# A change to a kernel

A Trainium2 kernel in Tile for eight cores. Each change is traced through the code before it is run; then its result is given, and at the end why.

## The inputs

From the reference program:

~~~python
kernel_name = 'mk_adj_preln_d4_adj_r2_6950bc'
~~~

The reference program's inputs, by name, type and shape, before any split over the cores:

~~~text
x: bfloat16 [3327, 64]
adj: bfloat16 [3327, 3327]
L0_gnn_W: bfloat16 [128, 64]
L0_gnn_b: bfloat16 [64]
L1_gnn_t: bfloat16 [1]
L1_gnn_B: bfloat16 [64, 64]
L1_gnn_W1: bfloat16 [65, 128]
L1_gnn_b1: bfloat16 [128]
L1_gnn_W2: bfloat16 [128, 64]
L1_gnn_b2: bfloat16 [64]
L2_gnn_weight: bfloat16 [64, 64]
L2_gnn_bias: bfloat16 [64]
L3_gnn_weight: bfloat16 [64, 64]
L3_gnn_bias: bfloat16 [64]
~~~

## The kernel

This version passes the check below. Parts that the changes do not touch are left out, as marked.

~~~python
import math
from contextlib import nullcontext
from concourse import mybir
import concourse.bass as bass
AF = mybir.ActivationFunctionType
ALU = mybir.AluOpType
AX = mybir.AxisListType
BF = mybir.dt.bfloat16
F32 = mybir.dt.float32
I16 = mybir.dt.int16
N = 3327
D = 64
R = 416
NT = 26
HOLE = 2912
EPS = 1e-5
TWO_T = 2.0 * math.atanh(1.0 - 1e-5)
BIG = float(2 ** 32)
KG = 72
TB = (2, 3, 0, 1)
def input_shard_spec():
    return {}
def kernel(tc, ins, outs):
# ... lines 24 to 27 left out
    with (
        tc.tile_pool(name="const", bufs=1) as cp,
        tc.tile_pool(name="keep", bufs=1) as kp,
        tc.tile_pool(name="work", bufs=2) as wp,
        tc.tile_pool(name="small", bufs=1) as sp,
        tc.tile_pool(name="psb", bufs=2, space=bass.MemoryType.PSUM) as pbig,
        tc.tile_pool(name="ps1", bufs=2, space=bass.MemoryType.PSUM) as pone,
        tc.tile_pool(name="pss", bufs=1, space=bass.MemoryType.PSUM) as psm,
    ):
        def big(dt=F32):
            w = 512 if dt == F32 else 1024
            return pbig.tile([128, 2, w], dt, name="big" + ("f" if dt == F32 else "h"), tag="big")
        def one():
            return pone.tile([128, 512], F32, name="one", tag="one")
        def acc():
            return [psm.tile([128, 512], F32, name="acc%d" % b, tag="acc%d" % b) for b in range(2)]
        def sm(shape, name, dt=F32):
            return sp.tile(shape, dt, name=name)
        pid = nc.sync.partition_id()
        row0 = nc.s_assert_within(pid * R - ((pid + 1) >> 3), 0, N - R,
                                  skip_runtime_bounds_check_because="pid is 0..7: the start is 416 pid, and 2911 for 7")
        row0 = nc.sync.snap(row0)
        piv = nc.vector.partition_id()
# ... lines 51 to 53 left out
        xloc = kp.tile([128, 4, D], BF, name="xloc")
        nc.sync.dma_start(out=xloc[:, 0:3, :], in_=x[bass.ds(row0, 384), :].rearrange("(t p) c -> p t c", p=128))
        nc.sync.dma_start(out=xloc[:, 3, :], in_=x[bass.ds(row0 + 384, 32), :].unsqueeze(0).to_broadcast([4, 32, 64]))
        slab = kp.tile([128, 4, 3328], BF, name="slab", tag="slab")
# ... lines 58 to 69 left out
        def load(name, src, shape, eng, keep=False):
            t = cp.tile(shape, BF, name=name)
            i = eng.dma_start(out=t[:], in_=src)
            if keep:
                tc.keep_in_program_order(i)
            return t
        W0 = ins["L0_gnn_W"]
        wab = cp.tile([64, 129], BF, name="wab")
# ... lines 78 to 87 left out
        w2 = load("w2", ins["L1_gnn_W2"][:, :], [128, 64], early)
        ident = cp.tile([128, 128], BF, name="ident")
        nc.gpsimd.memset(ident[:], 0.0)
        nc.gpsimd.affine_select(out=ident[:], in_=ident[:], compare_op=ALU.not_equal, fill=1.0, base=0,
                                pattern=[[-1, 128]], channel_multiplier=1)
        zt = cp.tile([128, 512], BF, name="zt")
        nc.vector.memset(zt[:], 0.0)
        epst = cp.tile([128, 1], F32, name="epst")
        nc.vector.memset(epst[:], EPS)
        sel = cp.tile([128, 4], BF, name="sel")
        nc.gpsimd.memset(sel[:], 1.0)
        nc.gpsimd.affine_select(out=sel[:], in_=sel[:], compare_op=ALU.is_ge, fill=0.0, base=0,
                                pattern=[[-32, 4]], channel_multiplier=1)
        nc.gpsimd.affine_select(out=sel[:], in_=sel[:], compare_op=ALU.is_ge, fill=0.0, base=31,
                                pattern=[[32, 4]], channel_multiplier=-1)
        blk = cp.tile([128, 1], F32, name="blk")
        nc.vector.tensor_copy(blk[:], sel[:, bass.ds(kb, 1)])
        h0 = kp.tile([128, 4, 66], BF, name="h0")
# ... lines 106 to 108 left out
        blk4 = cp.tile([128, 4], F32, name="blk4")
        nc.vector.memset(blk4[:], 1.0)
        nc.vector.tensor_copy(blk4[:, 3:4], blk[:])
        id4 = cp.tile([128, 32], BF, name="id4")
# ... lines 113 to 115 left out
        phalf = cp.tile([128, 4], F32, name="phalf")
        nc.gpsimd.memset(phalf[:], 0.5)
        wb65 = cp.tile([65, 65], F32, name="wb65")
        nc.gpsimd.memset(wb65[:], 0.0)
        nc.gpsimd.memset(wb65[64:65, 64:65], 1.0)
        nc.gpsimd.tensor_copy(wb65[0:64, 0:64], wab[:, 64:128])
        def warm(n, lhsT, rhs, ps):
            m, w = lhsT.shape[-1], rhs.shape[-1]
            for _ in range(n):
                nc.tensor.matmul(ps[0][0:m, 0:w], lhsT, rhs, start=True, stop=True)
        def bc(ap, n):
            return ap.unsqueeze(2).to_broadcast([128, n, D])
        def bt4(ap):
            return ap.unsqueeze(1).to_broadcast([128, 4, D])
        def own(T, t):
            if isinstance(T, list):
                return T[t // 2][:, 128 * (t % 2):128 * (t % 2) + 128]
            return T[:, 128 * t:128 * t + 128]
        def rep4(ap, K):
            return ap.unsqueeze(1).to_broadcast([K, 4, 32])
        def quad(ap):
            return ap.rearrange("c (k i) -> c k i", k=4)
        def sumsq(xc, ss, tag, split=(0, 1)):
            for t in TB:
                j = sp.tile([128, D], F32, name="junk%s%d" % (tag, t), tag="junk%d" % t)
                if t in split:
                    nc.vector.scalar_tensor_tensor(j[:], xc[:, t, :], 1.0, xc[:, t, :], ALU.mult, ALU.mult,
                                                   accum_out=ss[:, t:t + 1])
                else:
                    nc.scalar.activation(j[:], xc[:, t, :], AF.Square, accum_out=ss[:, t:t + 1])
        def rstd(xc, tag, split=(0, 1)):
            ss = sm([128, 4], "ss" + tag)
            sumsq(xc, ss, tag, split)
            rs = sm([128, 4], "rs" + tag)
            nc.scalar.activation(rs[:], ss[:], AF.Abs_reciprocal_sqrt, bias=epst[:], scale=1.0 / D)
            return rs
        def relu_scale(h, xc, rs):
            for t in TB:
                if t == 2:
                    nc.scalar.activation(h[:, t, :], xc[:, t, :], AF.Relu, scale=rs[:, t:t + 1])
                else:
                    nc.vector.tensor_scalar(h[:, t, :], xc[:, t, :], 0.0, rs[:, t:t + 1], ALU.max, ALU.mult)
        def mask_last(xc):
            nc.vector.tensor_scalar(xc[:, 3, :], xc[:, 3, :], blk[:, 0:1], None, ALU.mult)
        def transpose_own(h, K, f32=False):
            ps = [one(), one()]
            for t in range(3):
                o = (t % 2) * 128
                nc.tensor.matmul(ps[t // 2][0:K, o:o + 128], h[:, t, 0:K], (identf if f32 else ident)[:],
                                 start=True, stop=True)
            nc.tensor.matmul(ps[1][0:K, 128:160], h[:, 3, 0:K], (id4f if f32 else id4)[:], start=True, stop=True)
            return ps
        def evac_T(hT, ps, K, a, b):
            a(hT[:, 0:256], ps[0][0:K, 0:256])
            b(hT[:, 256:384], ps[1][0:K, 0:128])
            b(quad(hT[:, 384:512]), rep4(ps[1][0:K, 128:160], K))
        def gather(dst, src):
            with tc.collective(replica_groups=groups, shared_outs=[dst], sems=1) as cc:
                (recv,) = cc.sems
                cc.remote_dma_broadcast_einops(dst, src, remote_sem=recv, repeat="R p f -> S p R f")
                cc.wait_inc(recv, 16, acquire=[dst])
        def tcols(SG, K, j):
            if j < 24:
                return SG[0:K, j // 3, 128 * (j % 3):128 * (j % 3) + 128]
            return SGp[0:K, j - 24, :]
        def packed(g, K, name, eng):
            pk = kp.tile([128, 2, K], BF, name=name)
            s = [g[:, k:8:4, 3, 0:K] for k in range(4)]
            eng.tensor_tensor(pk[:], s[0], s[1], ALU.add)
            eng.tensor_tensor(pk[:], pk[:], s[2], ALU.add)
            eng.tensor_tensor(pk[:], pk[:], s[3], ALU.add)
            return pk
        def feat(g, pk, K, j):
            return g[:, j // 3, j % 3, 0:K] if j < 24 else pk[:, j - 24, 0:K]
        HALVES = ((0, 256), (256, R))
        def agg_mm(ps, M, lhsT, rhs, start, stop):
            for b, (lo, hi) in enumerate(HALVES):
                i = nc.tensor.matmul(ps[b][0:M, 0:hi - lo], lhsT, rhs[:, lo:hi], start=start, stop=stop)
            return i
        def evac_agg(ps, M, tag):
            aT = [sp.tile([M, 256], F32, name="aT%s%d" % (tag, b), tag="aT%d" % b) for b in range(2)]
            nc.scalar.copy(aT[0][:], ps[0][0:M, 0:256])
            nc.vector.tensor_copy(aT[1][:, 0:128], ps[1][0:M, 0:128])
            nc.vector.tensor_copy(quad(aT[1][:, 128:256]), rep4(ps[1][0:M, 128:160], M))
            return aT
        def aggregate(g, pk, wT, M):
            ps = acc()
            for j in range(NT):
                i = agg_mm(ps, M, feat(g, pk, M, j), wT[:, j, :], j == 0, j == NT - 1)
            return ps, i
        nc.scalar.preload_act_table(AF.Abs_reciprocal_sqrt)
        warm(10, ident[:], zt[:], acc())
        x0 = kp.tile([128, 4, D], F32, name="x0")
        nc.gpsimd.tensor_copy(x0[:], xloc[:])
        s = sm([128, 4], "s0")
        nc.vector.tensor_reduce(s[:], xloc[:], axis=AX.X, op=ALU.add)
        nm = sm([128, 4], "nm0")
        nc.vector.tensor_scalar(nm[:], s[:], -1.0 / D, None, ALU.mult)
        x0c = kp.tile([128, 4, D], F32, name="x0c")
        nc.vector.tensor_tensor(x0c[:], xloc[:], bc(nm[:], 4), ALU.add)
# ... lines 216 to 225 left out
        wl2 = load("wl2", ins["L2_gnn_weight"][:, :], [64, 64], nc.sync, True)
        bl2 = load("bl2", ins["L2_gnn_bias"][:].partition_broadcast(128), [128, 64], nc.sync, True)
        wl3 = load("wl3", ins["L3_gnn_weight"][:, :], [64, 64], nc.sync, True)
        bl3 = load("bl3", ins["L3_gnn_bias"][:].partition_broadcast(128), [128, 64], nc.sync, True)
        g0 = kp.tile([128, 8, 4, 66], BF, name="g0")
        gather(g0[:].rearrange("p r t c -> p r (t c)"), h0[:].rearrange("p t c -> p (t c)"))
        ps = transpose_own(h0, 64)
        hT0 = kp.tile([64, 512], BF, name="hT0")
        evac_T(hT0, ps, 64, nc.scalar.copy, nc.vector.tensor_copy)
        ps = big()
        for t in range(4):
            nc.tensor.matmul(ps[:, 0, t * 64:(t + 1) * 64], own(hT0[:], t), wab[:, 0:64], start=True, stop=True)
        A0 = kp.tile([128, 4, D], F32, name="A0")
# ... lines 239 to 241 left out
        btb = cp.tile([64, 64], BF, name="btb")
        nc.vector.tensor_copy(btb[:], bt_ps[0:64, 0, 0:64])
        btf = cp.tile([64, 64], F32, name="btf")
        nc.vector.tensor_copy(btf[:], btb[:])
        bts = cp.tile([64, 1], F32, name="bts")
        nc.vector.tensor_reduce(bts[:], btf[:], axis=AX.X, op=ALU.add)
        nc.vector.tensor_scalar(bts[:], bts[:], -1.0 / D, None, ALU.mult)
        btc = cp.tile([64, 64], F32, name="btc")
        nc.vector.tensor_scalar(btc[:], btf[:], bts[:, 0:1], None, ALU.add)
        pk0 = packed(g0, 65, "pk0", nc.gpsimd)
        spk = kp.tile([128, 2, 4, 128], BF, name="spk")
        for q in range(2):
            for t in range(4):
                nc.gpsimd.tensor_copy(quad(spk[:, q, t, :]),
                                      slab[:, t, :].rearrange("p (r s) -> p r s", s=R)[:, 4 * q:4 * q + 4, 384:416])
        adjT = kp.tile([128, NT, R], BF, name="adjT")
        aps = acc()
        agg_mm(aps, 65, h0[:, 0, 0:65], zt, True, False)
        for t in range(4):
            o = (t % 2) * 128
            nc.tensor.matmul(aps[t // 2][0:65, o:o + (128 if t < 3 else 32)], h0[:, t, 0:65],
                             (ident if t < 3 else id4)[:], start=False, stop=False)
        def adj_T(out_ps, j):
            for t in range(4):
                if j < 24:
                    c0 = R * (j // 3) + 128 * (j % 3)
                    src = slab[:, t, c0:c0 + 128]
                else:
                    src = spk[:, j - 24, t, :]
                w = 128 if t < 3 else 32
                nc.tensor.matmul(out_ps[:, 128 * t:128 * t + w], src, ident[:, 0:w], is_transpose=True,
                                 start=True, stop=True)
        k = 0
        for g in range(0, NT, 2):
# ... lines 276 to 279 left out
            else:
                ps = pone.tile([128, 1024], BF, name="oneh", tag="one")
# ... lines 282 to 287 left out
        aT = evac_agg(aps, 65, "0")
        ps = big()
# ... lines 290 to 294 left out
        deg = kp.tile([128, 4], F32, name="deg")
        nc.vector.tensor_scalar(deg[:], P0[:, :, 64], -1.0, None, ALU.add)
        z = kp.tile([128, 4, D], F32, name="z0")
        zr = kp.tile([128, 4, D], F32, name="zr")
# ... lines 299 to 302 left out
        for t in TB:
            nc.scalar.activation(zr[:, t, :], z[:, t, :], AF.Relu, accum_out=zm[:, t:t + 1])
            j = sp.tile([128, D], F32, name="junkz%d" % t, tag="junk%d" % t)
# ... lines 306 to 312 left out
        nc.vector.tensor_scalar(zm[:], zm[:], -1.0 / D, None, ALU.mult)
        nc.vector.tensor_tensor(z[:], zr[:], bc(zm[:], 4), ALU.add)
        x1c = kp.tile([128, 4, D], F32, name="x1c")
        for t in TB:
            x1i = nc.vector.scalar_tensor_tensor(x1c[:, t, :], z[:, t, :], zg[:, t:t + 1], x0c[:, t, :], ALU.mult, ALU.add)
        tri = cp.tile([128, 128], BF, name="tri")
        nc.gpsimd.memset(tri[:], 0.0)
        nc.gpsimd.affine_select(out=tri[:], in_=tri[:], compare_op=ALU.is_ge, fill=-128.0, base=0,
                                pattern=[[1, 128]], channel_multiplier=-1)
        nc.gpsimd.affine_select(out=tri[:], in_=tri[:], compare_op=ALU.not_equal, fill=16384.0, base=0,
                                pattern=[[-1, 128]], channel_multiplier=1)
        trib = cp.tile([128, 128], BF, name="trib")
        nc.gpsimd.affine_select(out=trib[:].rearrange("p (b i) -> p b i", b=4),
                                in_=tri[:].rearrange("p (b i) -> p b i", b=4), compare_op=ALU.is_ge, fill=0.0,
                                base=31, pattern=[[32, 4], [0, 32]], channel_multiplier=-1)
        esel = cp.tile([128, 160], BF, name="esel")
        nc.gpsimd.memset(esel[:], 0.0)
        nc.gpsimd.memset(esel[:, 31:32], 1.0)
        epk = cp.tile([128, 2, 128], BF, name="epk")
        nc.gpsimd.memset(epk[:], 0.0)
        for q in range(2):
            nc.gpsimd.tensor_copy(epk[:, q, 16 * q + 3:16 * q + 16:4], sel[:])
        upp = cp.tile([128, NT, 128], BF, name="upp")
        for a in range(0, 8, 2):
            uv = upp[:, 3 * a:3 * a + 6, :].rearrange("p (r t) m -> p r t m", t=3)
            nc.gpsimd.memset(uv, 0.0)
            nc.gpsimd.affine_select(out=uv, in_=uv, compare_op=ALU.is_ge, fill=-128.0, base=4 * a,
                                    pattern=[[4, 2], [1, 3], [0, 128]], channel_multiplier=-1)
        uv = upp[:, 24:26, :].rearrange("p q (k i) -> p q k i", k=4)
        nc.gpsimd.memset(upp[:, 24:26, :], 0.0)
        nc.gpsimd.affine_select(out=uv, in_=uv, compare_op=ALU.is_ge, fill=-128.0, base=3,
                                pattern=[[16, 2], [4, 4], [0, 32]], channel_multiplier=-1)
        st = kp.tile([128, R], BF, name="st")
        nc.gpsimd.memset(st[:], 0.0)
        nc.gpsimd.memset(st[32:60, :], 1.0)
        pm = cp.tile([KG, KG], BF, name="pm")
        nc.gpsimd.memset(pm[:], 0.0)
        nc.gpsimd.tensor_scalar(pm[:, 0:64], ident[0:KG, 0:64], -4.0, 0.0, ALU.mult, ALU.add)
        nc.gpsimd.tensor_copy(pm[:, 64:65], ident[0:KG, 64:65])
        nc.gpsimd.tensor_copy(pm[:, 65:67], ident[0:KG, 64:66])
        nc.gpsimd.tensor_scalar(pm[:, 67:68], ident[0:KG, 68:69], BIG, 0.0, ALU.mult, ALU.add)
        nc.gpsimd.tensor_scalar(pm[:, 68:69], ident[0:KG, 67:68], BIG, 0.0, ALU.mult, ALU.add)
        identf = cp.tile([128, 128], F32, name="identf")
        nc.gpsimd.tensor_copy(identf[:], ident[:])
        idf = identf[0:64, 0:64]
        id4f = cp.tile([128, 32], F32, name="id4f")
        nc.gpsimd.tensor_copy(id4f[:], id4[:])
        wl2f = cp.tile([66, 65], F32, name="wl2f")
        nc.gpsimd.memset(wl2f[:], 0.0)
        nc.gpsimd.memset(wl2f[64:66, 64:65], 1.0)
        nc.gpsimd.tensor_copy(wl2f[0:64, 0:64], wl2[:])
        wl3f = cp.tile([64, 64], F32, name="wl3f")
        nc.gpsimd.tensor_scalar(wl3f[:], wl3[:], float(2 ** 27), 0.0, ALU.mult, ALU.add)
        mask = kp.tile([128, NT, R], BF, name="mask", tag="slab")
        w3 = mask
        for g in range(0, NT, 2):
            nc.vector.tensor_scalar(mask[:, g:g + 2, :], adjT[:, g:g + 2, :], 0.0, None, ALU.not_equal)
        with tc.issue_after(post0.ins):
            sps = one()
# ... lines 372 to 374 left out
        nc.scalar.copy(st[0:32, :], sps[0:32, 0:R])
        def w3_tile(j, after, eng):
            ps = one()
            with tc.issue_after(after.ins):
                nc.tensor.matmul(ps[:, 0:R], (tri if j < 24 else trib)[:], mask[:, j, :], start=True, stop=False)
                nc.tensor.matmul(ps[:, 0:R], upp[:, j, :], st[:], start=False, stop=True)
            wi = w3[:, j, :].bitcast(I16)
            if eng is nc.scalar:
                nc.scalar.activation(wi, ps[:, 0:R], AF.Relu)
            else:
                nc.vector.tensor_scalar(wi, ps[:, 0:R], 0.0, None, ALU.max)
        rs = rstd(x1c, "1")
        mask_last(x1c)
        h1 = kp.tile([128, 4, D], BF, name="h1")
        relu_scale(h1, x1c, rs)
        tc.keep_in_program_order(nc.scalar.preload_act_table(AF.Tanh))
        g1 = kp.tile([128, 8, 4, D], BF, name="g1", tag="g")
        gather(g1[:].rearrange("p r t c -> p r (t c)"), h1[:].rearrange("p t c -> p (t c)"))
        x1 = kp.tile([128, 4, D], F32, name="x1")
        for t in TB:
            with tc.issue_after(x1i.ins):
                nc.vector.scalar_tensor_tensor(x1[:, t, :], zr[:, t, :], zg[:, t:t + 1], x0[:, t, :], ALU.mult, ALU.add)
        ps = transpose_own(h1, 64)
        hT1 = kp.tile([64, 512], BF, name="hT1")
        evac_T(hT1, ps, 64, nc.vector.tensor_copy, nc.vector.tensor_copy)
        ps = big()
        nc.tensor.matmul(ps[:, 0, 0:512], w1[:], hT1[:], start=True, stop=True)
        with tc.issue_after(x1i.ins):
            bias1 = cp.tile([128, 1], F32, name="bias1")
            nc.vector.scalar_tensor_tensor(bias1[:], w1t[:], tt[:, 0:1], b1[:], ALU.mult, ALU.add)
        t1 = kp.tile([128, 512], BF, name="t1")
        nc.scalar.activation(t1[:], ps[:, 0, 0:512], AF.Tanh, bias=bias1[:])
        tc.keep_in_program_order(nc.scalar.preload_act_table(AF.Abs_reciprocal_sqrt))
        for t in range(4):
            nc.tensor.matmul(ps[:, 1, 256 + t * 64:320 + t * 64], own(hT1[:], t), btb[:], start=True, stop=True)
        for t in range(4):
            nc.tensor.matmul(ps[:, 1, t * 64:(t + 1) * 64], own(t1[:], t), w2[:], start=True, stop=True)
        xb = kp.tile([128, 4, D], F32, name="xb")
        nc.vector.tensor_tensor(xb[:], ps[:, 1, 256:512].rearrange("p (t c) -> p t c", t=4), bc(deg[:], 4), ALU.mult)
        pre1 = kp.tile([128, 4, D], F32, name="pre1")
        nc.vector.tensor_tensor(pre1[:], x1[:], bt4(b2[:]), ALU.add)
        nc.vector.tensor_tensor(pre1[:], pre1[:], xb[:], ALU.subtract)
        nc.vector.tensor_tensor(pre1[:], ps[:, 1, 0:256].rearrange("p (t c) -> p t c", t=4), pre1[:], ALU.add)
        pms = sm([128, 4], "pms")
        nc.vector.tensor_reduce(pms[:], pre1[:], axis=AX.X, op=ALU.add)
        nc.vector.tensor_scalar(pms[:], pms[:], -1.0 / D, None, ALU.mult)
        pre1c = kp.tile([128, 4, D], F32, name="pre1c")
        nc.vector.tensor_tensor(pre1c[:], pre1[:], bc(pms[:], 4), ALU.add)
        pk1 = packed(g1, D, "pk1", nc.vector)
        aps, agg1 = aggregate(g1, pk1, adjT, 64)
        for j in range(4):
            w3_tile(j, agg1, nc.scalar)
        aT = evac_agg(aps, 64, "1")
        ps = big()
        for t in TB:
            pi = nc.tensor.matmul(ps[:, 0, t * 64:(t + 1) * 64], own(aT, t), btc[:], start=True, stop=True)
        ps2 = big()
        with tc.issue_after(pi.ins):
            for t in TB:
                pi = nc.tensor.matmul(ps2[:, 1, t * 64:(t + 1) * 64], own(aT, t), btf[:], start=True, stop=True)
        wps = acc()
        with tc.issue_after(pi.ins):
            warm(10, ident[:], zt[:], wps)
        x2c = kp.tile([128, 4, D], F32, name="x2c")
        for a in (2, 0):
            nc.vector.tensor_tensor(x2c[:, a:a + 2, :], ps[:, 0, a * 64:a * 64 + 128].rearrange("p (t c) -> p t c", t=2),
                                    pre1c[:, a:a + 2, :], ALU.add)
        rs = rstd(x2c, "2")
        x2 = kp.tile([128, 4, D], F32, name="x2")
        nc.vector.tensor_tensor(x2[:], ps2[:, 1, 0:256].rearrange("p (t c) -> p t c", t=4), pre1[:], ALU.add)
        h2 = kp.tile([128, 4, D], BF, name="h2")
        X = sm([128, 4], "X")
        def junk(t):
            return sp.tile([128, D], F32, name="junkX%d" % t, tag="junk%d" % t)
# ... lines 449 to 457 left out
        G = kp.tile([128, 4, KG], BF, name="G")
# ... lines 459 to 478 left out
        ps = transpose_own(G, KG)
        GT = kp.tile([KG, R], BF, name="GT")
        nc.scalar.copy(GT[:, 0:256], ps[0][0:KG, 0:256])
        nc.vector.tensor_copy(GT[:, 256:R], ps[1][0:KG, 0:160])
        GTr = kp.tile([64, 4, 32], BF, name="GTr")
        nc.gpsimd.tensor_copy(GTr[:], rep4(GT[0:64, 384:R], 64))
        SG = kp.tile([KG, 8, R], BF, name="SG")
        gather(SG[:], GT[:])
        SGp = kp.tile([KG, 2, 128], BF, name="SGp")
        nc.gpsimd.tensor_copy(SGp[:].rearrange("c q (k i) -> c (q k) i", k=4), SG[:, :, 384:R])
        GY = kp.tile([128, 8, 4, KG], BF, name="GY")
        gather(GY[:].rearrange("p r t c -> p r (t c)"), G[:].rearrange("p t c -> p (t c)"))
        ps = big()
        nc.tensor.matmul(ps[0:KG, 0, 0:R], pm[:], GT[:], start=True, stop=True)
        MT = kp.tile([KG, R], BF, name="MT")
        nc.scalar.copy(MT[:], ps[0:KG, 0, 0:R])
        for t in range(4):
            xwi = nc.tensor.matmul(ps[:, 1, t * 64:(t + 1) * 64], (GT[0:64, 128 * t:128 * t + 128] if t < 3 else GTr[:].rearrange("c k i -> c (k i)")), wl2[:], start=True, stop=True)
        xw = kp.tile([128, 4, D], F32, name="xw")
        nc.vector.tensor_tensor(xw[:], ps[:, 1, 0:256].rearrange("p (t c) -> p t c", t=4), bc(ab[:], 4), ALU.mult)
        c = sm([128, 4], "c")
        nc.vector.tensor_scalar(c[:], X[:], -1.0, 1.0, ALU.mult, ALU.add)
# ... lines 501 to 512 left out
        vall = kp.tile([128, NT, R], BF, name="vall")
        rvall = kp.tile([128, NT, R], BF, name="rvall")
# ... lines 515 to 517 left out
        steps = [(sum(steps[:i]), n) for i, n in enumerate(steps)]
        def pair_psum(n):
            if n == 2:
                ps = big()
                return [ps[:, 0, 0:R], ps[:, 1, 0:R]], ps[:, :, 0:R]
            ps = one()
            return [ps[:, 0:R]], ps[:, 0:R].unsqueeze(1)
        wps = acc()
        for g in range(0, NT, 2):
            n = 2
            ps = big()
            parts, ps = [ps[:, 0, 0:R], ps[:, 1, 0:R]], ps[:, :, 0:R]
            for k in range(n):
                ei = nc.tensor.matmul(parts[k], tcols(SG, 67, g + k), MT[0:67, :], start=True, stop=True)
            e2 = wp.tile([128, 2, R], F32, name="e2", tag="e2", bufs=3)
            nc.scalar.activation(e2[:, 0:n, :], ps, AF.Square)
            rv = rvall[:, g:g + n, :]
            v = vall[:, g:g + n, :]
            nc.vector.tensor_scalar(v, e2[:, 0:n, :], -1.0, 1e-12, ALU.add, ALU.max)
            nc.scalar.activation(rv, v, AF.Abs_reciprocal_sqrt)
            nc.vector.tensor_tensor(v, v, rv, ALU.mult)
            (nc.gpsimd if g < 22 else nc.vector).tensor_tensor(rv, rv, adjT[:, g:g + n, :], ALU.mult)
            warm(1, ident[:], vall[:, g, :], wps)
            if g // 2 in (1, 3, 5, 7, 9, 11):
                w3_tile(9 + g // 4, ei, nc.vector)
        tc.keep_in_program_order(nc.scalar.preload_act_table(AF.Ln))
        pky = packed(GY, 66, "pky", nc.gpsimd)
        Rps = acc()
        for g, n in steps:
            parts, ps = pair_psum(n)
            for k in range(n):
                j = g + k
                nc.tensor.matmul(parts[k], tcols(SG, 69, j), MT[0:69, :], start=True, stop=False)
                nc.tensor.matmul(parts[k], ident[:], vall[:, j, :], start=False, stop=True)
            L = wp.tile([128, 2, R], BF, name="L", bufs=3)
            nc.scalar.activation(L[:, 0:n, :], ps, AF.Ln)
            nc.vector.tensor_scalar(L[:, 0:n, :], L[:, 0:n, :], TWO_T, None, ALU.min)
            M = wp.tile([128, 2, R], BF, name="M", bufs=3)
            nc.vector.tensor_tensor(M[:, 0:n, :], L[:, 0:n, :], rvall[:, g:g + n, :], ALU.mult)
            for k in range(n):
                j = g + k
                last = agg_mm(Rps, 66, feat(GY, pky, 66, j), M[:, k, :], j == 0, j == NT - 1)
        tc.keep_in_program_order(nc.scalar.preload_act_table(AF.Tanh))
        for j in range(15, NT):
            w3_tile(j, last, nc.scalar if j < 21 else (nc.scalar, nc.vector)[j % 2])
        RT = evac_agg(Rps, 66, "2")
        pr, pr2 = big(), big()
        for t in TB:
            nc.tensor.matmul(pr[:, 1, t * 64:(t + 1) * 64], own(RT, t)[0:64, :], idf, start=True, stop=True)
        for t in TB:
            nc.tensor.matmul(pr2[:, 0, t * 65:(t + 1) * 65], own(RT, t), wl2f[:], start=True, stop=True)
        RW = pr2[:, 0, 0:260].rearrange("p (t c) -> p t c", t=4)
        Rr = pr[:, 1, 0:256].rearrange("p (t c) -> p t c", t=4)
        S = sm([128, 4], "S")
        RK = kp.tile([128, 4, D], F32, name="RK")
        for t in TB:
            j = sp.tile([128, D], F32, name="junkS%d" % t, tag="junk%d" % t)
# ... lines 575 to 580 left out
        T = kp.tile([128, 4, D], F32, name="T")
        for t in TB:
            nc.vector.scalar_tensor_tensor(T[:, t, :], xw[:, t, :], S[:, t:t + 1], RK[:, t, :], ALU.mult, ALU.add)
        vs = sm([128, 4], "vs")
        sumsq(T, vs, "T")
        vn = sm([128, 4], "vn")
        nc.gpsimd.tensor_tensor(vn[:], vs[:], phalf[:], ALU.pow)
# ... lines 588 to 594 left out
        Tc = kp.tile([128, 4, D], F32, name="Tc")
# ... lines 596 to 598 left out
        x3c = kp.tile([128, 4, D], F32, name="x3c")
        for t in TB:
            nc.vector.scalar_tensor_tensor(x3c[:, t, :], Tc[:, t, :], th[:, t:t + 1], x2c[:, t, :], ALU.mult, ALU.add)
        rs = rstd(x3c, "3", (0, 1, 2, 3))
        mask_last(x3c)
        h3 = kp.tile([128, 4, D], BF, name="h3")
        relu_scale(h3, x3c, rs)
        g3 = kp.tile([128, 8, 4, D], BF, name="g3", tag="g")
        gather(g3[:].rearrange("p r t c -> p r (t c)"), h3[:].rearrange("p t c -> p (t c)"))
        pre3 = kp.tile([128, 4, D], F32, name="pre3")
        for t in TB:
            nc.vector.scalar_tensor_tensor(pre3[:, t, :], T[:, t, :], th[:, t:t + 1], x2[:, t, :], ALU.mult, ALU.add)
        nc.vector.tensor_tensor(pre3[:], pre3[:], bt4(bl3[:]), ALU.add)
        mask_last(pre3)
        ps = transpose_own(pre3, 64, True)
        pT = kp.tile([64, R], F32, name="pT")
        nc.vector.tensor_copy(pT[:, 0:256], ps[0][0:64, 0:256])
        nc.vector.tensor_copy(pT[:, 256:R], ps[1][0:64, 0:160])
        pk3 = packed(g3, D, "pk3", nc.vector)
        fin = big()
        aps, _ = aggregate(g3, pk3, w3, 64)
        aT = sp.tile([64, R], F32, name="aT3")
        nc.scalar.copy(aT[:, 0:256], aps[0][0:64, 0:256])
        nc.scalar.copy(aT[:, 256:R], aps[1][0:64, 0:160])
        for t in range(4):
            o = fin[0:104, 0, t * 64:(t + 1) * 64]
            nc.tensor.matmul(o, pT[:, t:R:4], idf, start=True, stop=False)
            nc.tensor.matmul(o, aT[:, t:R:4], wl3f[:], start=False, stop=True)
        xo = kp.tile([104, 256], BF, name="xo")
        nc.vector.tensor_copy(xo[:], fin[0:104, 0, 0:256])
        xg = kp.tile([104, 8, 256], BF, name="xg")
        gather(xg[:], xo[:])
# ... lines 631 to 634 left out
~~~

## The check

Each version is built for the chip and then run in the instruction-level simulator with its race detector on. The run must end, and the outputs must be finite and agree with the reference within bounds. A version can fail by a data race, a semaphore race, a deadlock, NaN or inf, wrong values, a read of memory that it has not written, or a refusal by the build. The simulator fills memory that was never written with NaN and refuses most reads of bytes that still belong to an earlier tile. Tile gives a tile its slot at its first write; tiles of one tag take their slots in the order in which the code first writes them, while other ready work may be reordered; a deadlock over slots is found when the kernel is built. The race detector takes semaphore waits and drains, with what follows from them, as order. Queue order serves between TensorE's matmuls and transposes, except in the row-tile case below; on another engine it does not order a compute instruction's write after an earlier compute instruction's read, whatever the distance. It also counts as data races, when nothing orders them, two engines on one PSUM bank and 32-partition quadrant, reads included; two matmuls from different row tiles of one tiling mode into one bank and quadrant; and two Pool instructions in which different Q7 cores both read or both write the same 16 partitions, the cores being counted from each operand's start partition. A wait on an engine's compute instruction covers its earlier compute instructions. Most reads of SBUF or PSUM bytes last written under another tensor's name are refused, padding included.

## Change 1, to the kernel above

~~~diff
--- before.py
+++ after.py
@@ -43,6 +43,7 @@
             return [psm.tile([128, 512], F32, name="acc%d" % b, tag="acc%d" % b) for b in range(2)]
         def sm(shape, name, dt=F32):
             return sp.tile(shape, dt, name=name)
+        nc.scalar.preload_act_table(AF.Abs_reciprocal_sqrt)
         pid = nc.sync.partition_id()
         row0 = nc.s_assert_within(pid * R - ((pid + 1) >> 3), 0, N - R,
                                   skip_runtime_bounds_check_because="pid is 0..7: the start is 416 pid, and 2911 for 7")
@@ -157,13 +158,14 @@
                     nc.vector.tensor_scalar(h[:, t, :], xc[:, t, :], 0.0, rs[:, t:t + 1], ALU.max, ALU.mult)
         def mask_last(xc):
             nc.vector.tensor_scalar(xc[:, 3, :], xc[:, 3, :], blk[:, 0:1], None, ALU.mult)
+        tri_last = [None]
         def transpose_own(h, K, f32=False):
             ps = [one(), one()]
             for t in range(3):
                 o = (t % 2) * 128
                 nc.tensor.matmul(ps[t // 2][0:K, o:o + 128], h[:, t, 0:K], (identf if f32 else ident)[:],
                                  start=True, stop=True)
-            nc.tensor.matmul(ps[1][0:K, 128:160], h[:, 3, 0:K], (id4f if f32 else id4)[:], start=True, stop=True)
+            tri_last[0] = nc.tensor.matmul(ps[1][0:K, 128:160], h[:, 3, 0:K], (id4f if f32 else id4)[:], start=True, stop=True)
             return ps
         def evac_T(hT, ps, K, a, b):
             a(hT[:, 0:256], ps[0][0:K, 0:256])
@@ -183,8 +185,8 @@
             s = [g[:, k:8:4, 3, 0:K] for k in range(4)]
             eng.tensor_tensor(pk[:], s[0], s[1], ALU.add)
             eng.tensor_tensor(pk[:], pk[:], s[2], ALU.add)
-            eng.tensor_tensor(pk[:], pk[:], s[3], ALU.add)
-            return pk
+            i = eng.tensor_tensor(pk[:], pk[:], s[3], ALU.add)
+            return pk, i
         def feat(g, pk, K, j):
             return g[:, j // 3, j % 3, 0:K] if j < 24 else pk[:, j - 24, 0:K]
         HALVES = ((0, 256), (256, R))
@@ -198,15 +200,16 @@
             nc.vector.tensor_copy(aT[1][:, 0:128], ps[1][0:M, 0:128])
             nc.vector.tensor_copy(quad(aT[1][:, 128:256]), rep4(ps[1][0:M, 128:160], M))
             return aT
-        def aggregate(g, pk, wT, M):
+        def aggregate(g, pk, wT, M, mid=None):
             ps = acc()
             for j in range(NT):
+                if j == 8 and mid is not None:
+                    with tc.issue_after(i.ins):
+                        mid()
                 i = agg_mm(ps, M, feat(g, pk, M, j), wT[:, j, :], j == 0, j == NT - 1)
             return ps, i
-        nc.scalar.preload_act_table(AF.Abs_reciprocal_sqrt)
         warm(10, ident[:], zt[:], acc())
         x0 = kp.tile([128, 4, D], F32, name="x0")
-        nc.gpsimd.tensor_copy(x0[:], xloc[:])
         s = sm([128, 4], "s0")
         nc.vector.tensor_reduce(s[:], xloc[:], axis=AX.X, op=ALU.add)
         nm = sm([128, 4], "nm0")
@@ -248,12 +251,15 @@
         nc.vector.tensor_scalar(bts[:], bts[:], -1.0 / D, None, ALU.mult)
         btc = cp.tile([64, 64], F32, name="btc")
         nc.vector.tensor_scalar(btc[:], btf[:], bts[:, 0:1], None, ALU.add)
-        pk0 = packed(g0, 65, "pk0", nc.gpsimd)
+        pk0, pki = packed(g0, 65, "pk0", nc.gpsimd)
+        with tc.issue_after(pki.ins):
+            nc.gpsimd.tensor_copy(x0[:], xloc[:])
         spk = kp.tile([128, 2, 4, 128], BF, name="spk")
+        sl4 = slab[:].rearrange("p t (r s) -> p t r s", s=R)
         for q in range(2):
-            for t in range(4):
-                nc.gpsimd.tensor_copy(quad(spk[:, q, t, :]),
-                                      slab[:, t, :].rearrange("p (r s) -> p r s", s=R)[:, 4 * q:4 * q + 4, 384:416])
+            for t in range(0, 4, 2):
+                nc.vector.tensor_copy(spk[:, q, t:t + 2, :].rearrange("p t (k i) -> p t k i", k=4),
+                                      sl4[:, t:t + 2, 4 * q:4 * q + 4, 384:416])
         adjT = kp.tile([128, NT, R], BF, name="adjT")
         aps = acc()
         agg_mm(aps, 65, h0[:, 0, 0:65], zt, True, False)
@@ -315,54 +321,55 @@
         x1c = kp.tile([128, 4, D], F32, name="x1c")
         for t in TB:
             x1i = nc.vector.scalar_tensor_tensor(x1c[:, t, :], z[:, t, :], zg[:, t:t + 1], x0c[:, t, :], ALU.mult, ALU.add)
-        tri = cp.tile([128, 128], BF, name="tri")
-        nc.gpsimd.memset(tri[:], 0.0)
-        nc.gpsimd.affine_select(out=tri[:], in_=tri[:], compare_op=ALU.is_ge, fill=-128.0, base=0,
-                                pattern=[[1, 128]], channel_multiplier=-1)
-        nc.gpsimd.affine_select(out=tri[:], in_=tri[:], compare_op=ALU.not_equal, fill=16384.0, base=0,
-                                pattern=[[-1, 128]], channel_multiplier=1)
-        trib = cp.tile([128, 128], BF, name="trib")
-        nc.gpsimd.affine_select(out=trib[:].rearrange("p (b i) -> p b i", b=4),
-                                in_=tri[:].rearrange("p (b i) -> p b i", b=4), compare_op=ALU.is_ge, fill=0.0,
-                                base=31, pattern=[[32, 4], [0, 32]], channel_multiplier=-1)
-        esel = cp.tile([128, 160], BF, name="esel")
-        nc.gpsimd.memset(esel[:], 0.0)
-        nc.gpsimd.memset(esel[:, 31:32], 1.0)
-        epk = cp.tile([128, 2, 128], BF, name="epk")
-        nc.gpsimd.memset(epk[:], 0.0)
-        for q in range(2):
-            nc.gpsimd.tensor_copy(epk[:, q, 16 * q + 3:16 * q + 16:4], sel[:])
-        upp = cp.tile([128, NT, 128], BF, name="upp")
-        for a in range(0, 8, 2):
-            uv = upp[:, 3 * a:3 * a + 6, :].rearrange("p (r t) m -> p r t m", t=3)
-            nc.gpsimd.memset(uv, 0.0)
-            nc.gpsimd.affine_select(out=uv, in_=uv, compare_op=ALU.is_ge, fill=-128.0, base=4 * a,
-                                    pattern=[[4, 2], [1, 3], [0, 128]], channel_multiplier=-1)
-        uv = upp[:, 24:26, :].rearrange("p q (k i) -> p q k i", k=4)
-        nc.gpsimd.memset(upp[:, 24:26, :], 0.0)
-        nc.gpsimd.affine_select(out=uv, in_=uv, compare_op=ALU.is_ge, fill=-128.0, base=3,
-                                pattern=[[16, 2], [4, 4], [0, 32]], channel_multiplier=-1)
-        st = kp.tile([128, R], BF, name="st")
-        nc.gpsimd.memset(st[:], 0.0)
-        nc.gpsimd.memset(st[32:60, :], 1.0)
-        pm = cp.tile([KG, KG], BF, name="pm")
-        nc.gpsimd.memset(pm[:], 0.0)
-        nc.gpsimd.tensor_scalar(pm[:, 0:64], ident[0:KG, 0:64], -4.0, 0.0, ALU.mult, ALU.add)
-        nc.gpsimd.tensor_copy(pm[:, 64:65], ident[0:KG, 64:65])
-        nc.gpsimd.tensor_copy(pm[:, 65:67], ident[0:KG, 64:66])
-        nc.gpsimd.tensor_scalar(pm[:, 67:68], ident[0:KG, 68:69], BIG, 0.0, ALU.mult, ALU.add)
-        nc.gpsimd.tensor_scalar(pm[:, 68:69], ident[0:KG, 67:68], BIG, 0.0, ALU.mult, ALU.add)
-        identf = cp.tile([128, 128], F32, name="identf")
-        nc.gpsimd.tensor_copy(identf[:], ident[:])
-        idf = identf[0:64, 0:64]
-        id4f = cp.tile([128, 32], F32, name="id4f")
-        nc.gpsimd.tensor_copy(id4f[:], id4[:])
-        wl2f = cp.tile([66, 65], F32, name="wl2f")
-        nc.gpsimd.memset(wl2f[:], 0.0)
-        nc.gpsimd.memset(wl2f[64:66, 64:65], 1.0)
-        nc.gpsimd.tensor_copy(wl2f[0:64, 0:64], wl2[:])
-        wl3f = cp.tile([64, 64], F32, name="wl3f")
-        nc.gpsimd.tensor_scalar(wl3f[:], wl3[:], float(2 ** 27), 0.0, ALU.mult, ALU.add)
+        with tc.issue_after(pki.ins):
+            tri = cp.tile([128, 128], BF, name="tri")
+            nc.gpsimd.memset(tri[:], 0.0)
+            nc.gpsimd.affine_select(out=tri[:], in_=tri[:], compare_op=ALU.is_ge, fill=-128.0, base=0,
+                                    pattern=[[1, 128]], channel_multiplier=-1)
+            nc.gpsimd.affine_select(out=tri[:], in_=tri[:], compare_op=ALU.not_equal, fill=16384.0, base=0,
+                                    pattern=[[-1, 128]], channel_multiplier=1)
+            trib = cp.tile([128, 128], BF, name="trib")
+            nc.gpsimd.affine_select(out=trib[:].rearrange("p (b i) -> p b i", b=4),
+                                    in_=tri[:].rearrange("p (b i) -> p b i", b=4), compare_op=ALU.is_ge, fill=0.0,
+                                    base=31, pattern=[[32, 4], [0, 32]], channel_multiplier=-1)
+            esel = cp.tile([128, 160], BF, name="esel")
+            nc.gpsimd.memset(esel[:], 0.0)
+            nc.gpsimd.memset(esel[:, 31:32], 1.0)
+            epk = cp.tile([128, 2, 128], BF, name="epk")
+            nc.gpsimd.memset(epk[:], 0.0)
+            for q in range(2):
+                nc.gpsimd.tensor_copy(epk[:, q, 16 * q + 3:16 * q + 16:4], sel[:])
+            upp = cp.tile([128, NT, 128], BF, name="upp")
+            for a in range(0, 8, 2):
+                uv = upp[:, 3 * a:3 * a + 6, :].rearrange("p (r t) m -> p r t m", t=3)
+                nc.gpsimd.memset(uv, 0.0)
+                nc.gpsimd.affine_select(out=uv, in_=uv, compare_op=ALU.is_ge, fill=-128.0, base=4 * a,
+                                        pattern=[[4, 2], [1, 3], [0, 128]], channel_multiplier=-1)
+            uv = upp[:, 24:26, :].rearrange("p q (k i) -> p q k i", k=4)
+            nc.gpsimd.memset(upp[:, 24:26, :], 0.0)
+            nc.gpsimd.affine_select(out=uv, in_=uv, compare_op=ALU.is_ge, fill=-128.0, base=3,
+                                    pattern=[[16, 2], [4, 4], [0, 32]], channel_multiplier=-1)
+            st = kp.tile([128, R], BF, name="st")
+            nc.gpsimd.memset(st[:], 0.0)
+            nc.gpsimd.memset(st[32:60, :], 1.0)
+            pm = cp.tile([KG, KG], BF, name="pm")
+            nc.gpsimd.memset(pm[:], 0.0)
+            nc.gpsimd.tensor_scalar(pm[:, 0:64], ident[0:KG, 0:64], -4.0, 0.0, ALU.mult, ALU.add)
+            nc.gpsimd.tensor_copy(pm[:, 64:65], ident[0:KG, 64:65])
+            nc.gpsimd.tensor_copy(pm[:, 65:67], ident[0:KG, 64:66])
+            nc.gpsimd.tensor_scalar(pm[:, 67:68], ident[0:KG, 68:69], BIG, 0.0, ALU.mult, ALU.add)
+            nc.gpsimd.tensor_scalar(pm[:, 68:69], ident[0:KG, 67:68], BIG, 0.0, ALU.mult, ALU.add)
+            identf = cp.tile([128, 128], F32, name="identf")
+            nc.gpsimd.tensor_copy(identf[:], ident[:])
+            idf = identf[0:64, 0:64]
+            id4f = cp.tile([128, 32], F32, name="id4f")
+            nc.gpsimd.tensor_copy(id4f[:], id4[:])
+            wl2f = cp.tile([66, 65], F32, name="wl2f")
+            nc.gpsimd.memset(wl2f[:], 0.0)
+            nc.gpsimd.memset(wl2f[64:66, 64:65], 1.0)
+            nc.gpsimd.tensor_copy(wl2f[0:64, 0:64], wl2[:])
+            wl3f = cp.tile([64, 64], F32, name="wl3f")
+            nc.gpsimd.tensor_scalar(wl3f[:], wl3[:], float(2 ** 27), 0.0, ALU.mult, ALU.add)
         mask = kp.tile([128, NT, R], BF, name="mask", tag="slab")
         w3 = mask
         for g in range(0, NT, 2):
@@ -383,6 +390,17 @@
                 nc.scalar.activation(wi, ps[:, 0:R], AF.Relu)
             else:
                 nc.vector.tensor_scalar(wi, ps[:, 0:R], 0.0, None, ALU.max)
+        SG = kp.tile([128, 8, R], BF, name="SG")
+        SGp = kp.tile([128, 2, 128], BF, name="SGp")
+        MA = kp.tile([128, R], BF, name="MA")
+        MB = kp.tile([128, R], BF, name="MB")
+        pma = cp.tile([KG, KG], BF, name="pma")
+        with tc.issue_after(pki.ins):
+            nc.gpsimd.memset(SG[64:128], 0.0)
+            for o in (SGp, MA, MB):
+                nc.gpsimd.memset(o[64:128], 0.0)
+            nc.gpsimd.tensor_copy(pma[:], pm[:])
+            nc.gpsimd.memset(pma[:, 67:69], 0.0)
         rs = rstd(x1c, "1")
         mask_last(x1c)
         h1 = kp.tile([128, 4, D], BF, name="h1")
@@ -396,7 +414,7 @@
                 nc.vector.scalar_tensor_tensor(x1[:, t, :], zr[:, t, :], zg[:, t:t + 1], x0[:, t, :], ALU.mult, ALU.add)
         ps = transpose_own(h1, 64)
         hT1 = kp.tile([64, 512], BF, name="hT1")
-        evac_T(hT1, ps, 64, nc.vector.tensor_copy, nc.vector.tensor_copy)
+        evac_T(hT1, ps, 64, nc.vector.tensor_copy, nc.scalar.copy)
         ps = big()
         nc.tensor.matmul(ps[:, 0, 0:512], w1[:], hT1[:], start=True, stop=True)
         with tc.issue_after(x1i.ins):
@@ -405,25 +423,25 @@
         t1 = kp.tile([128, 512], BF, name="t1")
         nc.scalar.activation(t1[:], ps[:, 0, 0:512], AF.Tanh, bias=bias1[:])
         tc.keep_in_program_order(nc.scalar.preload_act_table(AF.Abs_reciprocal_sqrt))
-        for t in range(4):
-            nc.tensor.matmul(ps[:, 1, 256 + t * 64:320 + t * 64], own(hT1[:], t), btb[:], start=True, stop=True)
-        for t in range(4):
-            nc.tensor.matmul(ps[:, 1, t * 64:(t + 1) * 64], own(t1[:], t), w2[:], start=True, stop=True)
+        pk1, _ = packed(g1, D, "pk1", nc.vector)
+        def mid():
+            for t in range(4):
+                nc.tensor.matmul(p1[:, 1, 256 + t * 64:320 + t * 64], own(hT1[:], t), btb[:], start=True, stop=True)
+            for t in range(4):
+                nc.tensor.matmul(p1[:, 1, t * 64:(t + 1) * 64], own(t1[:], t), w2[:], start=True, stop=True)
+        p1 = ps
+        aps, agg1 = aggregate(g1, pk1, adjT, 64, mid)
         xb = kp.tile([128, 4, D], F32, name="xb")
-        nc.vector.tensor_tensor(xb[:], ps[:, 1, 256:512].rearrange("p (t c) -> p t c", t=4), bc(deg[:], 4), ALU.mult)
+        nc.vector.tensor_tensor(xb[:], p1[:, 1, 256:512].rearrange("p (t c) -> p t c", t=4), bc(deg[:], 4), ALU.mult)
         pre1 = kp.tile([128, 4, D], F32, name="pre1")
         nc.vector.tensor_tensor(pre1[:], x1[:], bt4(b2[:]), ALU.add)
         nc.vector.tensor_tensor(pre1[:], pre1[:], xb[:], ALU.subtract)
-        nc.vector.tensor_tensor(pre1[:], ps[:, 1, 0:256].rearrange("p (t c) -> p t c", t=4), pre1[:], ALU.add)
+        nc.vector.tensor_tensor(pre1[:], p1[:, 1, 0:256].rearrange("p (t c) -> p t c", t=4), pre1[:], ALU.add)
         pms = sm([128, 4], "pms")
         nc.vector.tensor_reduce(pms[:], pre1[:], axis=AX.X, op=ALU.add)
         nc.vector.tensor_scalar(pms[:], pms[:], -1.0 / D, None, ALU.mult)
         pre1c = kp.tile([128, 4, D], F32, name="pre1c")
         nc.vector.tensor_tensor(pre1c[:], pre1[:], bc(pms[:], 4), ALU.add)
-        pk1 = packed(g1, D, "pk1", nc.vector)
-        aps, agg1 = aggregate(g1, pk1, adjT, 64)
-        for j in range(4):
-            w3_tile(j, agg1, nc.scalar)
         aT = evac_agg(aps, 64, "1")
         ps = big()
         for t in TB:
@@ -432,9 +450,11 @@
         with tc.issue_after(pi.ins):
             for t in TB:
                 pi = nc.tensor.matmul(ps2[:, 1, t * 64:(t + 1) * 64], own(aT, t), btf[:], start=True, stop=True)
+        for j in range(4):
+            w3_tile(j, pi, nc.scalar)
         wps = acc()
         with tc.issue_after(pi.ins):
-            warm(10, ident[:], zt[:], wps)
+            warm(5, ident[:], zt[:], wps)
         x2c = kp.tile([128, 4, D], F32, name="x2c")
         for a in (2, 0):
             nc.vector.tensor_tensor(x2c[:, a:a + 2, :], ps[:, 0, a * 64:a * 64 + 128].rearrange("p (t c) -> p t c", t=2),
@@ -482,16 +502,16 @@
         nc.vector.tensor_copy(GT[:, 256:R], ps[1][0:KG, 0:160])
         GTr = kp.tile([64, 4, 32], BF, name="GTr")
         nc.gpsimd.tensor_copy(GTr[:], rep4(GT[0:64, 384:R], 64))
-        SG = kp.tile([KG, 8, R], BF, name="SG")
-        gather(SG[:], GT[:])
-        SGp = kp.tile([KG, 2, 128], BF, name="SGp")
-        nc.gpsimd.tensor_copy(SGp[:].rearrange("c q (k i) -> c (q k) i", k=4), SG[:, :, 384:R])
+        gather(SG[0:KG], GT[:])
+        nc.gpsimd.tensor_copy(SGp[0:KG].rearrange("c q (k i) -> c (q k) i", k=4), SG[0:KG, :, 384:R])
         GY = kp.tile([128, 8, 4, KG], BF, name="GY")
         gather(GY[:].rearrange("p r t c -> p r (t c)"), G[:].rearrange("p t c -> p (t c)"))
         ps = big()
-        nc.tensor.matmul(ps[0:KG, 0, 0:R], pm[:], GT[:], start=True, stop=True)
-        MT = kp.tile([KG, R], BF, name="MT")
-        nc.scalar.copy(MT[:], ps[0:KG, 0, 0:R])
+        nc.tensor.matmul(ps[0:KG, 0, 0:R], pma[:], GT[:], start=True, stop=True)
+        mbi = nc.tensor.matmul(ps[0:KG, 1, 0:R], pm[:], GT[:], start=True, stop=True)
+        nc.vector.tensor_copy(MB[0:KG, :], ps[0:KG, 1, 0:R])
+        ps = big()
+        nc.scalar.copy(MA[0:KG, :], ps[0:KG, 0, 0:R])
         for t in range(4):
             xwi = nc.tensor.matmul(ps[:, 1, t * 64:(t + 1) * 64], (GT[0:64, 128 * t:128 * t + 128] if t < 3 else GTr[:].rearrange("c k i -> c (k i)")), wl2[:], start=True, stop=True)
         xw = kp.tile([128, 4, D], F32, name="xw")
@@ -528,7 +548,7 @@
             ps = big()
             parts, ps = [ps[:, 0, 0:R], ps[:, 1, 0:R]], ps[:, :, 0:R]
             for k in range(n):
-                ei = nc.tensor.matmul(parts[k], tcols(SG, 67, g + k), MT[0:67, :], start=True, stop=True)
+                ei = nc.tensor.matmul(parts[k], tcols(SG, 128, g + k), MA[:], start=True, stop=True)
             e2 = wp.tile([128, 2, R], F32, name="e2", tag="e2", bufs=3)
             nc.scalar.activation(e2[:, 0:n, :], ps, AF.Square)
             rv = rvall[:, g:g + n, :]
@@ -537,17 +557,18 @@
             nc.scalar.activation(rv, v, AF.Abs_reciprocal_sqrt)
             nc.vector.tensor_tensor(v, v, rv, ALU.mult)
             (nc.gpsimd if g < 22 else nc.vector).tensor_tensor(rv, rv, adjT[:, g:g + n, :], ALU.mult)
-            warm(1, ident[:], vall[:, g, :], wps)
-            if g // 2 in (1, 3, 5, 7, 9, 11):
-                w3_tile(9 + g // 4, ei, nc.vector)
+            with tc.issue_after(ei.ins):
+                warm(1, ident[:], zt[:], wps)
+            if g < 24:
+                w3_tile(9 + g // 2, ei, nc.vector)
         tc.keep_in_program_order(nc.scalar.preload_act_table(AF.Ln))
-        pky = packed(GY, 66, "pky", nc.gpsimd)
+        pky, _ = packed(GY, 66, "pky", nc.gpsimd)
         Rps = acc()
         for g, n in steps:
             parts, ps = pair_psum(n)
             for k in range(n):
                 j = g + k
-                nc.tensor.matmul(parts[k], tcols(SG, 69, j), MT[0:69, :], start=True, stop=False)
+                nc.tensor.matmul(parts[k], tcols(SG, 128, j), MB[:], start=True, stop=False)
                 nc.tensor.matmul(parts[k], ident[:], vall[:, j, :], start=False, stop=True)
             L = wp.tile([128, 2, R], BF, name="L", bufs=3)
             nc.scalar.activation(L[:, 0:n, :], ps, AF.Ln)
@@ -558,8 +579,6 @@
                 j = g + k
                 last = agg_mm(Rps, 66, feat(GY, pky, 66, j), M[:, k, :], j == 0, j == NT - 1)
         tc.keep_in_program_order(nc.scalar.preload_act_table(AF.Tanh))
-        for j in range(15, NT):
-            w3_tile(j, last, nc.scalar if j < 21 else (nc.scalar, nc.vector)[j % 2])
         RT = evac_agg(Rps, 66, "2")
         pr, pr2 = big(), big()
         for t in TB:
@@ -581,6 +600,8 @@
         T = kp.tile([128, 4, D], F32, name="T")
         for t in TB:
             nc.vector.scalar_tensor_tensor(T[:, t, :], xw[:, t, :], S[:, t:t + 1], RK[:, t, :], ALU.mult, ALU.add)
+        wps = acc()
+        warm(2, identf[:], T[:].rearrange("p t c -> p (t c)"), wps)
         vs = sm([128, 4], "vs")
         sumsq(T, vs, "T")
         vn = sm([128, 4], "vn")
@@ -599,6 +620,7 @@
         x3c = kp.tile([128, 4, D], F32, name="x3c")
         for t in TB:
             nc.vector.scalar_tensor_tensor(x3c[:, t, :], Tc[:, t, :], th[:, t:t + 1], x2c[:, t, :], ALU.mult, ALU.add)
+        warm(2, identf[:], x3c[:].rearrange("p t c -> p (t c)"), wps)
         rs = rstd(x3c, "3", (0, 1, 2, 3))
         mask_last(x3c)
         h3 = kp.tile([128, 4, D], BF, name="h3")
@@ -611,19 +633,23 @@
         nc.vector.tensor_tensor(pre3[:], pre3[:], bt4(bl3[:]), ALU.add)
         mask_last(pre3)
         ps = transpose_own(pre3, 64, True)
+        for j in range(21, NT):
+            w3_tile(j, tri_last[0], (nc.scalar, nc.vector)[j % 2])
         pT = kp.tile([64, R], F32, name="pT")
         nc.vector.tensor_copy(pT[:, 0:256], ps[0][0:64, 0:256])
         nc.vector.tensor_copy(pT[:, 256:R], ps[1][0:64, 0:160])
-        pk3 = packed(g3, D, "pk3", nc.vector)
+        pk3, _ = packed(g3, D, "pk3", nc.vector)
         fin = big()
+        nc.tensor.matmul(fin[0:104, 0, 0:256], ident[:, 0:104], zt[:, 0:256], start=True, stop=False)
+        for t in range(4):
+            nc.tensor.matmul(fin[0:104, 0, t * 64:(t + 1) * 64], pT[:, t:R:4], idf, start=False, stop=False)
         aps, _ = aggregate(g3, pk3, w3, 64)
         aT = sp.tile([64, R], F32, name="aT3")
         nc.scalar.copy(aT[:, 0:256], aps[0][0:64, 0:256])
         nc.scalar.copy(aT[:, 256:R], aps[1][0:64, 0:160])
         for t in range(4):
             o = fin[0:104, 0, t * 64:(t + 1) * 64]
-            nc.tensor.matmul(o, pT[:, t:R:4], idf, start=True, stop=False)
-            nc.tensor.matmul(o, aT[:, t:R:4], wl3f[:], start=False, stop=True)
+            nc.tensor.matmul(o, aT[:, t:R:4], wl3f[:], start=False, stop=t == 3)
         xo = kp.tile([104, 256], BF, name="xo")
         nc.vector.tensor_copy(xo[:], fin[0:104, 0, 0:256])
         xg = kp.tile([104, 8, 256], BF, name="xg")
~~~

### Trace

1. The hunks, in order.
 - The Abs_reciprocal_sqrt preload moves to the top.
 - `transpose_own` records its last matmul in `tri_last`. `packed` returns a pair. `aggregate` gets a `mid` hook at j == 8.
 - The x0 copy moves behind pk0 on Pool. spk is copied by VectorE in four 4-dim copies.
 - The constants (tri to wl3f) go under `tc.issue_after(pki.ins)`.
 - SG and SGp grow to 128 partitions. MA, MB and pma are new, with Pool memsets of partitions 64 to 127 of SG, SGp, MA and MB.
 - `evac_T` for hT1 uses ScalarE as its second engine. The p1 matmuls move into the aggregate. The w3 tiles 0 to 3 move after btf, and a warm-up shrinks to 5.
 - The gather goes into SG[0:KG]. Two `pm`-type matmuls go into one `big()` tile, then a second `big()` follows with the MA copy and the xw matmuls.
 - The two distance loops use K=128. w3 tiles 9 to 20 sit in the first loop and 21 to 25 after the pre3 transpose.
 - There are fp32 warm-ups on T and x3c. `fin` accumulates under a single start.

2. Are all w3 tiles still made once? The loop calls `w3_tile(9 + g // 2, ...)` for g < 24: g=0 gives 9, g=10 gives 14, g=22 gives 20. Then `range(21, NT)` gives 21 to 25, and 0 to 3 stay. Previously the loop made 9 to 14 and the tail 15 to 25, so 4 to 8 lie in left-out lines in both versions. The coverage is equal.

3. Can tag "one" (2 slots) lock at the pre3 transpose? `transpose_own` takes both slots, and w3_tile 21 needs one before the pT copies appear in code. Those copies depend only on the transposes, so they are ready work that may be scheduled ahead of the blocked w3 evacuation. The slots come free. No cycle is formed by the printed lines.

4. Does every caller unpack `packed`? pk0, pk1, pky and pk3 all do. In `mid`, `p1 = ps` is set before `aggregate` is called, so the closure finds p1. Its eight matmuls write disjoint 64-column ranges of p1 bank 1, each complete in itself, and `first_mm` clears bits rather than data, as the Trainium skill's PSUM page states. p1 is not an accumulator bank of `acc`. Closed.

5. x0 and spk. x0 is written from xloc after pk0, and first read in x1, after g1's gather in code; the tracked dependency orders it. For spk, 3328 = 8 * 416, and `sl4[:, t:t+2, 4*q:4*q+4, 384:416]` is [128, 2, 4, 32], equal to the destination view. q=0,1 and t=0,2 cover all eight blocks. Legal SBUF operands for VectorE.

6. Pool memsets from partition 64. `SGp[64:128]` is written with cores counted from 64, so core 0 serves 64 to 79. Later `SGp[0:KG]` is written from 0, so core 4 serves 64 to 71. The same bytes are written by different cores. The skill's GPSIMD page says consecutive Pool instructions do not order the cores, so a wait is needed. This is a write-after-write on one tile, which Tile tracks and gives a semaphore. For SG, the gather lists `shared_outs=[dst]`, and peers write only after this core's ready signal, which follows the memset of rows 64 to 71.

7. Contraction rows 72 to 127. SG, SGp, MA and MB have zeros there from the memsets. Rows 69 to 71 of the `pm` product are zero, since pm columns 69 to 71 stay at the memset's 0. With `pma[:, 67:69]` at 0, the intended MA rows 67 and 68 are zero too, so K=128 is meant to equal the old K=67. The arithmetic intent holds provided MA[0:KG] receives the `pma` product.

8. Does it? The lines run:
 `ps = big()`
 `nc.tensor.matmul(ps[0:KG, 0, 0:R], pma[:], GT[:], ...)`
 `mbi = nc.tensor.matmul(ps[0:KG, 1, 0:R], pm[:], GT[:], ...)`
 `nc.vector.tensor_copy(MB[0:KG, :], ps[0:KG, 1, 0:R])`
 `ps = big()`
 `nc.scalar.copy(MA[0:KG, :], ps[0:KG, 0, 0:R])`
 Call the first tile P and the second Q. P bank 0 holds the `pma` product and P bank 1 the `pm` product; MB reads P bank 1. The name `ps` is then rebound to Q. The ScalarE copy therefore reads Q bank 0, partitions 0 to 71, columns 0 to 415.

9. Who writes Q bank 0 before that? Nothing between `ps = big()` and the copy. The matmuls after it write `ps[:, 1, t * 64:(t + 1) * 64]`, bank 1 only. The printed first loop calls `ps = big()` afresh. So Q bank 0 has no writer at all, while P bank 0 has no reader. Could Q alias P's bytes by luck? Tag "big" has two slots; whichever slot Q gets, its bytes were last written under an earlier tile's name, and such a read is refused. Q's first access in code is a read, so no write gives it content. No schedule changes this, since the binding is made in Python.

10. Remaining places, briefly. `fin`: one start over columns 0 to 255 of partitions 0 to 103 with zt sets the bits, then pT and aT terms add with start=False, the same bank and row tile. The warm-ups on T and x3c write only wps[0], never read; their successor `acc()` in the g3 aggregate waits for release. The left-out lines between them could hold another `acc()`, which is not decided here. SBUF growth is MA and MB less MT, plus pma: about 1 KiB.

11. Weighing: the read of Q bank 0 is certain on every schedule and precedes the first loop that would use MA. The other places closed or are only possible. The forecast is a refused read of bytes that the tile never wrote. The build could object to a tile read before its first write, but the nature of the fault stays an unwritten read.

Verdict before the run: it reads memory that it has not written, or goes out of bounds (chance of passing: 3 in 100).

### Result

The version read memory that it had not written, or went out of bounds.

~~~text
concourse.bass_interp.WorkerFailure: Worker process crashed during simulation: 1 (exit code 1), 2 (exit code 1), 3 (exit code 1), 4 (exit code 1), 5 (exit code 1), 6 (exit code 1), 7 (exit code 1), 8 (exit code 1)
Worker 1 raised RuntimeError: Attempt to read data for psum tensor bigf_857 (id: 35) accessed memory that's potentially conflicting with
- bigf_659 (line 39, id: 22)
(The other workers' errors are in this exception's `raised`, and on stderr.)
~~~

## Why change 1 failed

Another version passed the same check. Against the failing version:

~~~diff
--- before.py
+++ after.py
@@ -509,9 +509,9 @@
         ps = big()
         nc.tensor.matmul(ps[0:KG, 0, 0:R], pma[:], GT[:], start=True, stop=True)
         mbi = nc.tensor.matmul(ps[0:KG, 1, 0:R], pm[:], GT[:], start=True, stop=True)
+        nc.scalar.copy(MA[0:KG, :], ps[0:KG, 0, 0:R])
         nc.vector.tensor_copy(MB[0:KG, :], ps[0:KG, 1, 0:R])
         ps = big()
-        nc.scalar.copy(MA[0:KG, :], ps[0:KG, 0, 0:R])
         for t in range(4):
             xwi = nc.tensor.matmul(ps[:, 1, t * 64:(t + 1) * 64], (GT[0:64, 128 * t:128 * t + 128] if t < 3 else GTr[:].rearrange("c k i -> c (k i)")), wl2[:], start=True, stop=True)
         xw = kp.tile([128, 4, D], F32, name="xw")
~~~

The message names a tile from `big()`, `bigf_857`, that is read while its bytes still belong to an earlier tile, `bigf_659`. The reader is `nc.scalar.copy(MA[0:KG, :], ps[0:KG, 0, 0:R])`: the message names no instruction, but the version that passed differs only in where this line stands.

The `pma` product goes into bank 0 and the `pm` product into bank 1 of one tile. The MB copy reads bank 1. Then `ps = big()` rebinds the name, and the MA copy reads bank 0 of the new tile. Nothing writes that bank: the matmuls after it write only `ps[:, 1, ...]`. Tag "big" has `bufs=2`, so the new tile reuses a slot last written under another name. The code shows the missing write; the refusal rule is the check's, that most reads of bytes last written under another tensor's name are refused.

The repair puts the MA copy above the rebinding and removes the one below. MA then reads the `pma` product, and the second tile is used only in bank 1, which its matmuls write. This cures the fault.

A chip would be harmed (not run): the Trainium skill's PSUM page says nothing resets PSUM data between uses, so MA would take leftover contents and the first distance loop would multiply by them.

The trace in hindsight. The forecast was right. Steps 8 and 9 decided it: the name is rebound, so the copy reads a bank that no line writes; the message's pair of "big" tiles fits.

Step 6 guessed that the peers' writes wait for a ready signal "which follows the memset"; the gather's ready signal is not printed. Step 2 leaned on left-out lines for tiles 4 to 8, and step 10 left a possible further `acc()` open. The repaired version passes with all these lines, so the check objects to none of them; for a chip that settles nothing.

To carry over. When a change inserts another tile allocation that rebinds a name such as `ps`, follow each later read of that name to the tile it now means, and find the line that writes that bank of that tile.
